# A change to a kernel

A Trainium2 kernel in raw Bass. Each change is traced through the code before it is run; then its result is given, and at the end why.

## The inputs

From the reference program:

~~~python
kernel_name = 'mk_decoder_preln_d2_seqx_r8_97f2d3'
~~~

The reference program's inputs, by name, type and shape:

~~~text
x: float32 [64, 128, 128]
ctx_1024: float32 [64, 77, 128]
mask_Bx1x1xS2_bk0: bool [64, 1, 1, 77]
L0_attn_Wq: float32 [8, 128, 16]
L0_attn_bq: float32 [8, 16]
L0_attn_Wk: float32 [8, 128, 16]
L0_attn_bk: float32 [8, 16]
L0_attn_Wv: float32 [8, 128, 16]
L0_attn_bv: float32 [8, 16]
L0_attn_Wc2q: float32 [8, 16, 8]
L0_attn_bc2q: float32 [8, 8]
L0_attn_Wo: float32 [128, 128]
L0_attn_bo: float32 [128]
L0_attn_g1: float32 [128]
L0_attn_beta1: float32 [128]
L0_attn_g2: float32 [128]
L0_attn_beta2: float32 [128]
L0_attn_W1: float32 [128, 512]
L0_attn_b1: float32 [512]
L0_attn_Wm: float32 [512, 8]
L0_attn_bm: float32 [8]
L0_attn_Wqo: float32 [8, 512]
L0_attn_bqo: float32 [512]
L0_attn_W2: float32 [512, 128]
L0_attn_b2: float32 [128]
L0_xattn_Wq: float32 [128, 128]
L0_xattn_bq: float32 [128]
L0_xattn_Wk: float32 [128, 128]
L0_xattn_bk: float32 [128]
L0_xattn_Wv: float32 [128, 128]
L0_xattn_bv: float32 [128]
L0_xattn_Wo: float32 [128, 128]
L0_xattn_bo: float32 [128]
L0_ffn_router_w: float32 [8, 128]
L0_ffn_gate_w: float32 [8, 352, 128]
L0_ffn_up_w: float32 [8, 352, 128]
L0_ffn_down_w: float32 [8, 128, 352]
L1_attn_wq_w: float32 [128, 128]
L1_attn_wq_b: float32 [128]
L1_attn_wk_w: float32 [128, 128]
L1_attn_wk_b: float32 [128]
L1_attn_wv_w: float32 [128, 128]
L1_attn_wv_b: float32 [128]
L1_attn_wo_w: float32 [128, 128]
L1_attn_wo_b: float32 [128]
L1_xattn_Wq: float32 [128, 128]
L1_xattn_bq: float32 [128]
L1_xattn_Wk: float32 [128, 128]
L1_xattn_bk: float32 [128]
L1_xattn_Wv: float32 [128, 128]
L1_xattn_bv: float32 [128]
L1_xattn_Wc: float32 [128, 128]
L1_xattn_bc: float32 [128]
L1_ffn_w1: float32 [512, 128]
L1_ffn_b1: float32 [512]
L1_ffn_w2: float32 [128, 512]
L1_ffn_b2: float32 [128]
~~~

## The kernel

This version passes the check below. Parts that the changes do not touch are left out, as marked.

~~~python
import math
from contextlib import ExitStack
import numpy as np
import concourse.bass as bass
from concourse import mybir
F32 = mybir.dt.float32
BF16 = mybir.dt.bfloat16
ALU = mybir.AluOpType
ACT = mybir.ActivationFunctionType
AX = mybir.AxisListType
P = 128
D = 128
S = 128
GB = 4
T = GB * S
LN_EPS = 1e-5
H16, HD8 = 16, 8
TERMS = 6
ROWS = HD8 * TERMS
HALF = 64
MASKED = -(2.0 ** 100)
def wait(eng, sem, value):
    if isinstance(value, int) and value <= 0:
        return
    eng.wait_ge(sem, value)
def wait_apart(eng, sem, value, waits_met):
# ... lines 27 to 37 stand in the diff
                iteration(3 * r + (first + j), (first + j) % 3)
    else:
        for g in range(first, first + 3 * rounds):
            iteration(g, g % 3)
    for g in range(first + 3 * rounds, n_groups + after):
# ... lines 43 to 48 stand in the diff
    NK = GB * TK
    chunks = [(0, 6), (6, 12), (12, 16)] if cross else [(0, 4), (4, 8), (8, 12), (12, 16)]
    NCH = len(chunks)
    PAIRS = H16 // 2
    ctx = ExitStack()
    with ctx:
        def sb(n, shape, dt=F32):
            return ctx.enter_context(nc.sbuf_tensor(f"{name}_{n}", shape, dt))
        def ps(n, shape):
            return ctx.enter_context(nc.psum_tensor(f"{name}_{n}", shape, F32))
        def sem(n):
            return nc.alloc_semaphore(f"{name}_{n}")
        wq, wk, wv, wo = (sb(n, [D, D]) for n in ("wq", "wk", "wv", "wo"))
        bq, bk = sb("bq", [D, 1]), sb("bk", [D, 1])
        bqs = sb("bqs", [D, 1])
# ... lines 64 to 69 stand in the diff
        rstd = sb("rstd", [P, GB])
        xn = sb("xn", [P, GB, D])
        xnT = sb("xnT", [D, T])
        qf, kf = sb("qf", [D, T]), sb("kf", [D, NK])
        r1q, r1k = sb("r1q", [D, T]), sb("r1k", [D, NK])
        q3, k3 = sb("q3", [D, 3, T], BF16), sb("k3", [D, 3, NK], BF16)
        V9 = sb("V9", [P, 3, GB, H16, HD8 + 1])
        negm = sb("negm", [P, 2, H16, GB])
        mT = sb("mT", [GB * H16, 2, S], BF16)
        PR = sb("PR", [P, GB, H16, S])
        rs = sb("rs", [P, 2, H16])
# ... lines 81 to 87 stand in the diff
        if mask == "given":
            mask_u8 = sb("mask_u8", [1, n_groups * NK], mybir.dt.uint8)
            mask_bf = sb("mask_bf", [1, n_groups * NK], BF16)
# ... lines 91 to 101 stand in the diff
        pool_set = sem("pool_set")
        setup = sem("setup")
        ones_in = sem("ones_in")
        ctx_in = sem("ctx_in")
        bn_done, stats, var_ready, rstd_ready, xn_ready = (sem(n) for n in ("bn_done", "stats", "var_ready", "rstd_ready", "xn_ready"))
        xnT_ps, xnT_sb, cT_ps, cT_sb = (sem(n) for n in ("xnT_ps", "xnT_sb", "cT_ps", "cT_sb"))
        q_ps, q_sb, k_ps, k_sb, v_ps, v_sb = (sem(n) for n in ("q_ps", "q_sb", "k_ps", "k_sb", "v_ps", "v_sb"))
        q_split, k_split, q_written, k_written, q_stacked, k_stacked = (sem(n) for n in ("q_split", "k_split", "q_written", "k_written", "q_stacked", "k_stacked"))
        mask_row = sem("mask_row")
        s1_ps, s1_max = sem("s1_ps"), sem("s1_max")
        m_ps, m_sb, m_written, m_stacked = (sem(n) for n in ("m_ps", "m_sb", "m_written", "m_stacked"))
        s2_ps, p_sb = sem("s2_ps"), sem("p_sb")
        o_ps, o_rs, o_sb, oT_ps, oT_sb, y_ps, x_biased, x_out = (sem(n) for n in ("o_ps", "o_rs", "o_sb", "oT_ps", "oT_sb", "y_ps", "x_biased", "x_out"))
        N_WEIGHTS = 8
        N_SETUP = 5 if mask == "given" else 4
        Q_READS = 4
        K_READS = 4 if mask else 2
        with nc.Block() as block:
            @block.sync
            def _(sp):
                for dst, src in ((wq, w["wq"]), (wk, w["wk"]), (wv, w["wv"]), (wo, w["wo"]), (bq, w["bq"]), (bk, w["bk"])):
                    sp.dma_start(dst[:, :], src).then_inc(weights_in, 16)
                for dst, src in ((bv, w["bv"]), (bo, w["bo"])):
                    sp.dma_start(dst[:, :], src.broadcast_to([P, D])).then_inc(weights_in, 16)
# ... lines 126 to 174 stand in the diff
                nc.gpsimd.memset(eps[:, :], LN_EPS).then_inc(pool_set, 1)
                nc.gpsimd.memset(zero2[:, :], 0.0).then_inc(setup, 1)
                wait(pool, pool_set, 2)
                if mask == "given":
                    wait(pool, ones_in, 16)
                    nc.gpsimd.tensor_scalar(mask_bf[:, :], mask_u8[:, :], MASKED, 0.0, ALU.mult, ALU.add).then_inc(setup, 1)
                wait(pool, weights_in, 16 * N_WEIGHTS)
                def split(first, full, rest, parts, done, g):
                    wait(pool, first, 2 * g + 2)
                    nc.gpsimd.tensor_tensor(rest[:, :], full[:, :], parts[:, 0, :], ALU.subtract).then_inc(done, 1)
                    nc.gpsimd.tensor_tensor(parts[:, 1, :], full[:, :], parts[:, 0, :], ALU.subtract).then_inc(done, 1)
# ... lines 186 to 193 stand in the diff
                        wait(pool, stats, a + 1)
                        nc.gpsimd.tensor_tensor(vare[:, :], mv[:, :, 1], eps[:, :], ALU.add).then_inc(var_ready, 1)
                        wait(pool, var_ready, a + 1)
                        nc.gpsimd.tensor_tensor(rstd[:, :], vare[:, :], minus_half[:, :], ALU.pow).then_inc(rstd_ready, 1)
                    if does(g, 0, n_groups):
# ... lines 199 to 208 stand in the diff
                scale = 1.0 / math.sqrt(HD8)
                nc.scalar.activation(bqs[:, :], bq[:, :], ACT.Copy, scale=scale).then_inc(setup, 1)
                wait(act, setup, N_SETUP)
                def exps(g, b):
                    for h in range(2):
                        n = 8 * g + 2 * b + h
                        wait(act, s2_ps, n + 1)
                        if h == 0 and b % 2 == 0:
# ... lines 217 to 242 stand in the diff
                        nc.scalar.activation(k3[:, 0, :], mB[:, 0:NK], ACT.Identity, bias=bk[:, 0:1], scale=1.0).then_inc(k_sb, 1)
                        nc.scalar.activation(kf[:, :], mB[:, 0:NK], ACT.Identity, bias=bk[:, 0:1], scale=1.0).then_inc(k_sb, 1)
# ... lines 245 to 254 stand in the diff
                nc.vector.memset(V9[:, :, :, :, HD8:HD8 + 1], 1.0).then_inc(setup, 1)
                wait(dve, weights_in, 16 * N_WEIGHTS)
                def maxima(g, b):
                    for c, (h0, h1) in enumerate(chunks):
                        n = NCH * (GB * g + b) + c
                        wait(dve, s1_ps, n + 1)
                        if b == 0 and c == 0:
                            wait(dve, m_ps, g)
                        nc.vector.tensor_reduce(negm[:, 0, h0:h1, b],
                                                s1[(NCH * b + c) % 2][:, 0:(h1 - h0) * TK].rearrange("p (h t) -> p h t", t=TK),
                                                axis=AX.X, op=ALU.max, negate=True).then_inc(s1_max, 1)
                def heads_out(g, j):
# ... lines 267 to 273 stand in the diff
                    nc.vector.tensor_tensor(On[:, 2 * j:2 * j + 2, :, :].rearrange("p b h e -> p (b h) e"),
                                            bank[:, :, :, 0:HD8].rearrange("p b h e -> p (b h) e"),
# ... lines 276 to 297 stand in the diff
                        for b in range(GB):
# ... lines 299 to 308 stand in the diff
                        wait(dve, m_ps, g + 2)
                        wait(dve, m_written, 32 * (g + 1))
                        nc.vector.tensor_copy(mT[:, 0, :], mA[0:GB * H16, 0:S]).then_inc(m_sb, 1)
                        wait(dve, m_sb, 2 * (g + 1) + 1)
# ... lines 313 to 331 stand in the diff
                wait(pe, weights_in, 16 * N_WEIGHTS)
                wait(pe, setup, N_SETUP)
                def scores_rows(g, k, b):
                    if b == 0:
                        wait(pe, q_stacked, 16 * Q_READS * (g + 1))
                        wait(pe, k_stacked, 16 * K_READS * (g + 1))
                    for c, (h0, h1) in enumerate(chunks):
                        n = NCH * (GB * g + b) + c
                        wait(pe, s1_max, n - 1)
                        for h in range(h0, h1):
                            last = nc.tensor.matmul(s1[(NCH * b + c) % 2][:, (h - h0) * TK:(h - h0 + 1) * TK],
                                                    QST[:, k, h, b * S:(b + 1) * S], KST[:, k, h // 2, b * TK:(b + 1) * TK],
                                                    start=True, stop=True)
                        last.then_inc(s1_ps, 1)
                def scores_keys(g, k, b):
                    if b == 0:
                        wait(pe, m_stacked, 32 * (g + 1))
                    for h in range(2):
                        n = 8 * g + 2 * b + h
                        wait(pe, p_sb, n - 1)
                        for j in range(4):
                            pair = 4 * h + j
                            last = nc.tensor.matmul(s2[h][0:TK, 2 * j:2 * j + 2, :], KST[:, k, pair, b * TK:(b + 1) * TK],
                                                    QST[:, k, 2 * pair:2 * pair + 2, b * S:(b + 1) * S], start=True, stop=True)
                        last.then_inc(s2_ps, 1)
                def values(g, k, j):
                    bank = (mA if j == 0 else mB)[:, 0:2 * H16 * (HD8 + 1)].rearrange("p (b h e) -> p b h e", b=2, h=H16)
                    wait(pe, v_sb, g + 1)
                    for b in range(2):
                        bb = 2 * j + b
                        wait(pe, p_sb, 8 * g + 2 * bb + 2)
                        for h in range(H16):
# ... lines 364 to 377 stand in the diff
                        if isinstance(g, int) and g < 1:
                            wait(pe, q_sb, 2 * a)
                            wait(pe, m_sb, 2 * (g + 1))
# ... lines 381 to 444 stand in the diff
QMAX = 127.0
CLIP = 1e-5
def ternary_ffn(nc, env, n_groups, w):
    x, ident = env["x"], env["ident"]
    ctx = ExitStack()
    with ctx:
        def sb(n, shape, dt=F32):
            return ctx.enter_context(nc.sbuf_tensor(f"ffn_{n}", shape, dt))
        def ps(n, shape, dt=F32):
            return ctx.enter_context(nc.psum_tensor(f"ffn_{n}", shape, dt))
# ... lines 455 to 465 left out
        stat6 = sb("stat6", [P, GB, 6])
# ... lines 467 to 472 left out
        vare2, spare = sb("vare2", [P, GB]), sb("spare", [P, 1])
        out1, out2 = sb("out1", [P, 3, GB]), sb("out2", [P, 3, GB])
        big1, int1 = sb("big1", [P, GB, D]), sb("int1", [P, GB, D], BF16)
        int1T = sb("int1T", [D, 3, T], BF16)
# ... lines 477 to 482 left out
        xT_bank = ps("xT", [P, T], BF16)
# ... lines 484 to 488 left out
        bn_done, stats, var_ready, rstd_ready, xn_done, q1_ready, r1_ready, chain1, int1_ready, xT_ps, xT_sb = (
            sem(n) for n in ("bn_done", "stats", "var_ready", "rstd_ready", "xn_done", "q1_ready", "r1_ready", "chain1", "int1_ready", "xT_ps", "xT_sb"))
# ... lines 491 to 493 left out
        t_ps, t_sb, y_ps, x_biased, x_out = (sem(n) for n in ("t_ps", "t_sb", "y_ps", "x_biased", "x_out"))
        with nc.Block() as block:
            @block.sync
            def _(sp):
                sp.dma_start(w1f[:, :], w["w1"]).then_inc(weights_in, 16)
                sp.dma_start(w2f[:, :, :], w["w2"].rearrange("(c p) n -> p c n", p=P)).then_inc(weights_in, 16)
                sp.dma_start(b1[:, :], w["b1"].broadcast_to([P, FF])).then_inc(weights_in, 16)
                sp.dma_start(b2[:, :], w["b2"].broadcast_to([P, D])).then_inc(weights_in, 16)
                wait(sp, weights_in, 64)
            @block.gpsimd
            def _(pool):
# ... lines 505 to 508 left out
                def iteration(g, k):
# ... lines 510 to 524 left out
                    if does(g, 0, n_groups):
                        wait(pool, xn_done, g + 1)
                        xg = x[:, bass.ds(GB * g, GB), :]
# ... lines 528 to 538 left out
            def _(act):
                wait(act, weights_in, 64)
                def iteration(g, k):
                    a, b = g + 2, g + 1
                    A, B, C = does(g, 2, n_groups), does(g, 1, n_groups), does(g, 0, n_groups)
# ... lines 544 to 567 left out
            def _(dve):
# ... lines 569 to 597 left out
                def iteration(g, k):
                    a, b, ka, kb = g + 2, g + 1, (k + 2) % 3, (k + 1) % 3
                    A, B, C = does(g, 2, n_groups), does(g, 1, n_groups), does(g, 0, n_groups)
# ... lines 601 to 623 left out
                    if A:
                        wait(dve, rstd_ready, a + 1)
                        for j in range(GB):
                            last = nc.vector.tensor_scalar(xn[:, j, :], x[:, bass.ds(GB * a + j, 1), :].rearrange("p o c -> p (o c)"),
# ... lines 628 to 632 left out
                        factors(r1_ready, m1, r1, a1, i1, f1, out1, ka, 0, chain1, a)
                        for j in range(GB):
                            last = nc.vector.tensor_scalar(big1[:, j, :], xn[:, j, :], f1[:, j:j + 1], MAGIC, ALU.mult, ALU.add)
# ... lines 636 to 639 left out
                    if B:
                        wait(dve, max2, b + 1)
                        factors(r2_ready, m2, r2, a2, i2, f2, out2, kb, 1, chain2, b)
                        for j in range(GB):
                            last = nc.vector.tensor_scalar(big2[:, j, :], hid[:, j, :], f2[:, j:j + 1], MAGIC, ALU.mult, ALU.add)
# ... lines 645 to 647 left out
                        nc.vector.tensor_scalar(int2[:, kb, :, :], big2[:, :, :], MAGIC, QMAX, ALU.subtract, ALU.min).then_inc(int2_ready, 1)
                    if C:
                        wait(dve, x_biased, g + 1)
                        wait(dve, y_ps, GB * g + GB)
                        for j in range(GB):
                            xj = x[:, bass.ds(GB * g + j, 1), :].rearrange("p o c -> p (o c)")
                            last = nc.vector.scalar_tensor_tensor(xj, y_bank[:, j, :], out2[:, k, j:j + 1], xj, ALU.mult, ALU.add)
                        last.then_inc(x_out, 1)
                groups_loop(dve, n_groups, iteration)
                wait(dve, x_out, n_groups)
            @block.tensor
            def _(pe):
# ... lines 660 to 664 left out
                def iteration(g, k):
                    a, b, ka, kb = g + 2, g + 1, (k + 2) % 3, (k + 1) % 3
                    A, B, C = does(g, 2, n_groups), does(g, 1, n_groups), does(g, 0, n_groups)
                    for j in range(GB):
                        if B:
# ... lines 670 to 672 left out
                            nc.tensor.matmul(h_bank[j % 2][:, :], int1T[:, kb, j * S:(j + 1) * S], w1i[:, :], start=True, stop=True).then_inc(h_ps, 1)
                        if C:
# ... lines 675 to 681 left out
                            if j == 0:
                                wait(pe, x_out, g)
                            for c in range(FCH):
                                last = nc.tensor.matmul(y_bank[:, j, :], int2T[:, j % 2, c * P:(c + 1) * P], w2i[:, c, :], start=(c == 0), stop=(c == FCH - 1))
                            last.then_inc(y_ps, 1)
                    if A:
                        wait(pe, int1_ready, a + 1)
                        wait(pe, xT_sb, a)
                        for j in range(GB):
# ... lines 691 to 700 stand in the diff
    ctx = ExitStack()
    with ctx:
        def sb(n, shape, dt=F32):
            return ctx.enter_context(nc.sbuf_tensor(f"comp_{n}", shape, dt))
# ... lines 705 to 716 left out
        with nc.Block() as block:
            @block.sync
            def _(sp):
# ... lines 720 to 722 left out
                for dst, src in ((b1, q["b1"]), (bqo, q["bqo"])):
                    for c in range(CH):
                        sp.dma_start(dst[:, c:c + 1], src[c * P:(c + 1) * P].unsqueeze(1)).then_inc(loaded, 16)
                sp.dma_start(bm[:, :], q["bm"].unsqueeze(0).broadcast_to([P, NQ])).then_inc(loaded, 16)
                sp.dma_start(b2[:, :], q["b2"].unsqueeze(0).broadcast_to([P, D])).then_inc(loaded, 16)
# ... lines 728 to 735 left out
            def _(dve):
                nc.vector.memset(env["w_out"][:, :, :], 0.0).then_inc(zeroed, 1)
                wait(dve, loaded, 16 * 17)
                nc.vector.tensor_copy(b1w[:, :, :], b1[:, :].unsqueeze(2).broadcast_to([P, CH, P])).then_inc(spread, 1)
                nc.vector.tensor_copy(bqow[:, :, :], bqo[:, :].unsqueeze(2).broadcast_to([P, CH, P])).then_inc(spread, 1)
                wait(dve, product, 4)
                nc.vector.tensor_copy(env["w_in"][:, :], banks[0][:, 0:NQ]).then_inc(read, 1)
                nc.vector.tensor_tensor(env["b_in"][:, :], banks[1][:, 0:NQ], bm[:, :], ALU.add).then_inc(read, 1)
                nc.vector.tensor_tensor(env["b_out"][:, :], banks[3][:, 0:D], b2[:, :], ALU.add).then_inc(read, 1)
# ... lines 745 to 755 left out
def quantum_block(nc, env, n_groups, q):
    x, ident = env["x"], env["ident"]
    H, HD, NQ = 8, 16, 8
# ... lines 759 to 763 left out
    with ctx:
        def sb(n, shape, dt=F32):
            return ctx.enter_context(nc.sbuf_tensor(f"a0_{n}", shape, dt))
        def ps(n, shape):
            return ctx.enter_context(nc.psum_tensor(f"a0_{n}", shape, F32))
# ... lines 769 to 771 left out
        env.update(w_in=sb("w_in", [D, NQ]), b_in=sb("b_in", [P, NQ]), w_out=sb("w_out", [P, GB, D]), b_out=sb("b_out", [P, D]))
        quantum_composites(nc, env, q)
        wq, wk, wv, wo, wc, blocks = (sb(n, [D, D]) for n in ("wq", "wk", "wv", "wo", "wc", "blocks"))
        bq, bk, bc = sb("bq", [D, 1]), sb("bk", [D, 1]), sb("bc", [D, 1])
        bv, bo, g1, beta1, g2, beta2 = (sb(n, [P, D]) for n in ("bv", "bo", "g1", "beta1", "g2", "beta2"))
# ... lines 777 to 781 left out
        xnT = sb("xnT", [D, T])
# ... lines 783 to 791 left out
        oT, resid, r, x1, x1b, x1T, y, yh = (sb(n, [P, GB, D]) for n in ("oT", "resid", "r", "x1", "x1b", "x1T", "y", "yh"))
# ... lines 793 to 796 left out
        pt_b, o_b, mA, mB = ps("pt_b", [P, 4, S]), ps("o_b", [P, GB, H, HD]), ps("mA", [P, 512]), ps("mB", [P, 512])
# ... lines 798 to 809 left out
        N = n_groups
        def loop(eng, iteration):
            groups_loop(eng, N, iteration, after=2)
        with nc.Block() as block:
            @block.sync
            def _(sp):
# ... lines 816 to 828 left out
                def iteration(g, k):
                    a, b, ka, kb = g + 2, g + 1, (k + 2) % 3, (k + 1) % 3
# ... lines 831 to 856 left out
                nc.vector.tensor_copy(spare[:, :], norm["stat6"][:, 0, 0:1])
# ... lines 858 to 864 left out
            spare = sb("spare", [P, 1])
            @block.gpsimd
            def _(pool):
# ... lines 868 to 880 left out
                def iteration(g, k):
                    a, d, e, ka = g + 2, g - 1, g - 2, (k + 2) % 3
# ... lines 883 to 900 left out
                    if does(g, -2, N):
# ... lines 902 to 906 left out
                        xg = x[:, bass.ds(GB * e, GB), :]
# ... lines 908 to 918 left out
            def _(act):
# ... lines 920 to 927 left out
                def iteration(g, k):
                    a, b, d, e, ka = g + 2, g + 1, g - 1, g - 2, (k + 2) % 3
                    A, B, C, DD, E = (does(g, s, N) for s in (2, 1, 0, -1, -2))
# ... lines 931 to 1000 left out
            def _(dve):
# ... lines 1002 to 1025 left out
                def iteration(g, k):
                    a, b, d, e, ka = g + 2, g + 1, g - 1, g - 2, (k + 2) % 3
                    A, B, C, DD, E = (does(g, s, N) for s in (2, 1, 0, -1, -2))
# ... lines 1029 to 1034 left out
                        nc.vector.tensor_copy(spare[:, :], norms[0]["stat6"][:, 0, 0:1])
# ... lines 1036 to 1121 left out
            def _(pe):
# ... lines 1123 to 1152 left out
                def iteration(g, k):
                    a, b, d, e, ka, kb = g + 2, g + 1, g - 1, g - 2, (k + 2) % 3, (k + 1) % 3
                    A, B, C, DD, E = (does(g, s, N) for s in (2, 1, 0, -1, -2))
# ... lines 1156 to 1242 left out
EXPERTS, INNER = 8, 352
def experts(nc, env, n_groups, w):
    x, ident = env["x"], env["ident"]
# ... lines 1246 to 1249 left out
    N = n_groups
    ctx = ExitStack()
    with ctx:
        def sb(n, shape, dt=F32):
            return ctx.enter_context(nc.sbuf_tensor(f"moe_{n}", shape, dt))
        def ps(n, shape, dt=F32):
            return ctx.enter_context(nc.psum_tensor(f"moe_{n}", shape, dt))
# ... lines 1257 to 1264 left out
        stat6, mv, vare, rstd, spare = sb("stat6", [P, GB, 6]), sb("mv", [P, GB, 2]), sb("vare", [P, GB]), sb("rstd", [P, GB]), sb("spare", [P, 1])
        xn = sb("xn", [P, GB, D])
        xnT = sb("xnT", [D, 3, T])
        top, score, first = sb("top", [P, GB]), sb("score", [P, GB, EXPERTS]), sb("first", [P, GB])
# ... lines 1269 to 1276 left out
        weights_in, consts, bn_done, stats, var_ready, rstd_ready, xn_ready = (
            sem(n) for n in ("weights_in", "consts", "bn_done", "stats", "var_ready", "rstd_ready", "xn_ready"))
        xnT_ps, xnT_sb, logits_ps, top_sb, score_sb, first_sb, chosen_sb, chosen_ps, chosenT_sb = (
            sem(n) for n in ("xnT_ps", "xnT_sb", "logits_ps", "top_sb", "score_sb", "first_sb", "chosen_sb", "chosen_ps", "chosenT_sb"))
        pick_ps, mine_sb, g_ps, u_ps, gated_sb, hid_sb, d_ps, yT_sb, y_ps, x_out = (
            sem(n) for n in ("pick_ps", "mine_sb", "g_ps", "u_ps", "gated_sb", "hid_sb", "d_ps", "yT_sb", "y_ps", "x_out"))
        N_WEIGHTS = 3 + CH
        with nc.Block() as block:
# ... lines 1285 to 1308 left out
            def _(act):
                wait(act, weights_in, 16 * N_WEIGHTS)
                def iteration(g, k):
                    a, ka = g + 1, (k + 1) % 3
                    A, B = does(g, 1, N), does(g, 0, N)
# ... lines 1314 to 1334 left out
            def _(dve):
# ... lines 1336 to 1342 left out
                def iteration(g, k):
                    a, ka = g + 1, (k + 1) % 3
                    A, B = does(g, 1, N), does(g, 0, N)
# ... lines 1346 to 1395 left out
            def _(pe):
# ... lines 1397 to 1408 left out
                def iteration(g, k):
                    a, ka = g + 1, (k + 1) % 3
                    A, B = does(g, 1, N), does(g, 0, N)
# ... lines 1412 to 1454 left out
    x, ident = env["x"], env["ident"]
# ... lines 1456 to 1474 left out
    QST, KST = env["QST"], env["KST"]
# ... lines 1476 to 1513 left out
def plain_phase(nc, env, n_groups, name, a, names, cross, mask):
    wq, bq, wk, bk, wv, bv, wo, bo = names
# ... lines 1516 to 1521 left out
    with ctx:
        env = dict(env)
        env["QST"] = ctx.enter_context(nc.sbuf_tensor(f"{name}_QST", [P, 3, H16, T], BF16))
        env["KST"] = ctx.enter_context(nc.sbuf_tensor(f"{name}_KST", [P, 3, H16 // 2, T], BF16))
# ... lines 1526 to 1532 left out
            "ident": ctx.enter_context(nc.sbuf_tensor("ident", [P, P], F32)),
        }
        n_groups = n_seqs // GB
# ... lines 1536 to 1584 left out
~~~

## The check

Each version is built for the chip and then run in the instruction-level simulator with its race detector on. The run must end, and the outputs must be finite and agree with the reference within bounds. A version can fail by a data race, a semaphore race, a deadlock, NaN or inf, wrong values, a read of memory that it has not written, or a refusal by the build. The simulator fills memory that was never written with NaN and refuses most reads of bytes that still belong to an earlier tile.

## Change 1, to the kernel above

~~~diff
--- before.py
+++ after.py
@@ -27,11 +27,11 @@
     wait(eng, sem, value)
     if not isinstance(value, int):
         eng.sem_inc(waits_met, 1)
-def groups_loop(eng, n_groups, iteration, after=0):
-    first = 3 if after else 2
-    for g in range(-2, first):
+def groups_loop(eng, n_groups, iteration, ahead=2, after=0):
+    first = max(2, 1 + after)
+    for g in range(-ahead, first):
         iteration(g, g % 3)
-    rounds = (n_groups - 2 - first) // 3
+    rounds = max(0, (n_groups - ahead - first) // 3)
     if rounds > 1:
         with eng.Fori(0, rounds) as r:
             for j in range(3):
@@ -43,6 +43,10 @@
         iteration(g, g % 3)
 def does(g, ahead, n_groups):
     return not isinstance(g, int) or 0 <= g + ahead < n_groups
+def before(g, ahead, n_groups):
+    return min(max(g + ahead, 0), n_groups) if isinstance(g, int) else g + ahead
+def through(g, ahead, n_groups):
+    return before(g + 1, ahead, n_groups)
 def plain_attention(nc, env, name, n_groups, cross, w, mask):
     x, ident, QST, KST = env["x"], env["ident"], env["QST"], env["KST"]
     TK = 77 if cross else S
@@ -64,6 +68,7 @@
         bv, bo = sb("bv", [P, D]), sb("bo", [P, D])
         stat6 = sb("stat6", [P, GB, 6])
         mv = sb("mv", [P, GB, 2])
+        spare = sb("spare", [P, 1])
         vare = sb("vare", [P, GB])
         minus_half = sb("minus_half", [P, GB])
         eps = sb("eps", [P, GB])
@@ -81,7 +86,7 @@
         On = sb("On", [P, GB, H16, HD8])
         oT = sb("oT", [D, T])
         zero2 = sb("zero2", [2, T], BF16)
-        mrow = sb("mrow", [1, T], BF16) if mask == "zero_key" else None
+        mrow = sb("mrow", [1, 3, T], BF16) if mask == "zero_key" else None
         if cross:
             cx = sb("cx", [TK, GB, D])
             cT = sb("cT", [D, NK])
@@ -91,11 +96,11 @@
         s1 = [ps(f"s1{i}", [P, 512]) for i in range(2)]
         s2 = [ps(f"s2{i}", [P, 8, S]) for i in range(2)]
         mA, mB = ps("mA", [P, 512]), ps("mB", [P, 512])
-        Dq = nc.dram_tensor(f"{name}_Dq", [D, TERMS, T], BF16, kind="Internal").ap()
-        Dk = nc.dram_tensor(f"{name}_Dk", [D, TERMS, NK], BF16, kind="Internal").ap()
+        Dq = [nc.dram_tensor(f"{name}_Dq{i}", [D, TERMS, T], BF16, kind="Internal").ap() for i in range(3)]
+        Dk = [nc.dram_tensor(f"{name}_Dk{i}", [D, TERMS, NK], BF16, kind="Internal").ap() for i in range(3)]
         Dm = nc.dram_tensor(f"{name}_Dm", [H16, 2, GB, S], BF16, kind="Internal").ap()
-        Dq_rows = Dq.rearrange("(g p i) r n -> p (i r) g n", p=2, i=HD8)
-        Dk_rows = Dk.rearrange("(g p i) r n -> p (i r) g n", p=2, i=HD8)
+        Dq_rows = [t.rearrange("(g p i) r n -> p (i r) g n", p=2, i=HD8) for t in Dq]
+        Dk_rows = [t.rearrange("(g p i) r n -> p (i r) g n", p=2, i=HD8) for t in Dk]
         Dm_rows = Dm.rearrange("(g p) j b s -> p j g (b s)", p=2)
         weights_in = sem("weights_in")
         sp_waits_met = sem("sp_waits_met")
@@ -126,49 +131,49 @@
                 if mask == "given":
                     sp.dma_start(mask_u8[:, :], w["mask"]).then_inc(ones_in, 16)
                 def iteration(g, k):
-                    a, ka, kb = g + 2, (k + 2) % 3, (k + 1) % 3
+                    a, r, b, ka, kr, kb = g + 3, g + 2, g + 1, k, (k + 2) % 3, (k + 1) % 3
                     if does(g, 2, n_groups):
-                        wait_apart(sp, q_split, 3 * a + 3, sp_waits_met)
-                        sp.dma_start(Dq[:, 0:3, :], q3[:, 0:1, :].broadcast_to([D, 3, T])).then_inc(q_written, 16)
-                        sp.dma_start(Dq[:, 3:5, :], q3[:, 1:2, :].broadcast_to([D, 2, T])).then_inc(q_written, 16)
-                        sp.dma_start(Dq[:, 5:6, :], q3[:, 2:3, :]).then_inc(q_written, 16)
+                        wait_apart(sp, s2_ps, 8 * g, sp_waits_met)
+                        wait_apart(sp, q_stacked, 16 * Q_READS * r, sp_waits_met)
+                        wait_apart(sp, q_written, 48 * r + 48, sp_waits_met)
+                        for p in range(2):
+                            row = HALF * p
+                            sp.dma_start(QST[row:row + ROWS, kr, p::2, :], Dq_rows[kr][p]).then_inc(q_stacked, 16)
+                            sp.dma_start(QST[row + ROWS:row + ROWS + 2, kr, p::2, :],
+                                         zero2[:, :].unsqueeze(1).broadcast_to([2, PAIRS, T])).then_inc(q_stacked, 16)
+                        wait_apart(sp, k_stacked, 16 * K_READS * r, sp_waits_met)
+                        wait_apart(sp, k_written, 48 * r + 48, sp_waits_met)
+                        if mask == "zero_key":
+                            wait_apart(sp, mask_row, r + 1, sp_waits_met)
+                        for p in range(2):
+                            row = HALF * p
+                            sp.dma_start(KST[row:row + ROWS, kr, :, 0:NK], Dk_rows[kr][p]).then_inc(k_stacked, 16)
+                            if mask:
+                                src = mrow[:, kr, :] if mask == "zero_key" else mask_bf[:, bass.ds(NK * r, NK)]
+                                sp.dma_start(KST[row + ROWS + 2:row + ROWS + 3, kr, :, 0:NK],
+                                             src.unsqueeze(1).broadcast_to([1, PAIRS, NK])).then_inc(k_stacked, 16)
                     if does(g, 1, n_groups):
-                        wait_apart(sp, m_sb, 2 * (g + 1) + 2, sp_waits_met)
+                        wait_apart(sp, m_sb, 2 * b + 2, sp_waits_met)
                         for j in range(2):
                             sp.dma_start(Dm[:, j, :, :], mT[:, j, :]).then_inc(m_written, 16)
-                    if does(g, 2, n_groups):
-                        wait_apart(sp, s2_ps, 8 * g, sp_waits_met)
-                        wait_apart(sp, q_stacked, 16 * Q_READS * a, sp_waits_met)
-                        wait_apart(sp, q_written, 48 * a + 48, sp_waits_met)
+                        wait_apart(sp, m_stacked, 32 * b, sp_waits_met)
+                        wait_apart(sp, m_written, 32 * b + 32, sp_waits_met)
                         for p in range(2):
-                            r = HALF * p
-                            sp.dma_start(QST[r:r + ROWS, ka, p::2, :], Dq_rows[p]).then_inc(q_stacked, 16)
-                            sp.dma_start(QST[r + ROWS:r + ROWS + 2, ka, p::2, :],
-                                         zero2[:, :].unsqueeze(1).broadcast_to([2, PAIRS, T])).then_inc(q_stacked, 16)
-                    if does(g, 1, n_groups):
-                        wait_apart(sp, m_stacked, 32 * (g + 1), sp_waits_met)
-                        wait_apart(sp, m_written, 32 * (g + 1) + 32, sp_waits_met)
-                        for p in range(2):
-                            r = HALF * p + ROWS
-                            sp.dma_start(QST[r:r + 2, kb, p::2, :], Dm_rows[p]).then_inc(m_stacked, 16)
-                    if does(g, 2, n_groups):
+                            row = HALF * p + ROWS
+                            sp.dma_start(QST[row:row + 2, kb, p::2, :], Dm_rows[p]).then_inc(m_stacked, 16)
+                    if does(g, 3, n_groups):
+                        wait_apart(sp, q_split, 3 * a + 3, sp_waits_met)
+                        wait_apart(sp, q_stacked, 16 * Q_READS * (a - 2), sp_waits_met)
+                        sp.dma_start(Dq[ka][:, 0:3, :], q3[:, 0:1, :].broadcast_to([D, 3, T])).then_inc(q_written, 16)
+                        sp.dma_start(Dq[ka][:, 3:5, :], q3[:, 1:2, :].broadcast_to([D, 2, T])).then_inc(q_written, 16)
+                        sp.dma_start(Dq[ka][:, 5:6, :], q3[:, 2:3, :]).then_inc(q_written, 16)
                         wait_apart(sp, k_split, 3 * a + 3, sp_waits_met)
-                        sp.dma_start(Dk[:, 0:3, :], k3[:, 0:3, :]).then_inc(k_written, 16)
-                        sp.dma_start(Dk[:, 3:5, :], k3[:, 0:2, :]).then_inc(k_written, 16)
-                        sp.dma_start(Dk[:, 5:6, :], k3[:, 0:1, :]).then_inc(k_written, 16)
-                        if mask == "zero_key":
-                            wait_apart(sp, mask_row, a + 1, sp_waits_met)
-                        wait_apart(sp, k_stacked, 16 * K_READS * a, sp_waits_met)
-                        wait_apart(sp, k_written, 48 * a + 48, sp_waits_met)
-                        for p in range(2):
-                            r = HALF * p
-                            sp.dma_start(KST[r:r + ROWS, ka, :, 0:NK], Dk_rows[p]).then_inc(k_stacked, 16)
-                            if mask:
-                                src = mrow[:, :] if mask == "zero_key" else mask_bf[:, bass.ds(NK * a, NK)]
-                                sp.dma_start(KST[r + ROWS + 2:r + ROWS + 3, ka, :, 0:NK],
-                                             src.unsqueeze(1).broadcast_to([1, PAIRS, NK])).then_inc(k_stacked, 16)
+                        wait_apart(sp, k_stacked, 16 * K_READS * (a - 2), sp_waits_met)
+                        sp.dma_start(Dk[ka][:, 0:3, :], k3[:, 0:3, :]).then_inc(k_written, 16)
+                        sp.dma_start(Dk[ka][:, 3:5, :], k3[:, 0:2, :]).then_inc(k_written, 16)
+                        sp.dma_start(Dk[ka][:, 5:6, :], k3[:, 0:1, :]).then_inc(k_written, 16)
                 wait(sp, setup, N_SETUP)
-                groups_loop(sp, n_groups, iteration)
+                groups_loop(sp, n_groups, iteration, ahead=3, after=1)
             @block.gpsimd
             def _(pool):
                 nc.gpsimd.memset(minus_half[:, :], -0.5).then_inc(pool_set, 1)
@@ -186,8 +191,8 @@
                     wait(pool, done, 3 * g + 2)
                     nc.gpsimd.tensor_tensor(parts[:, 2, :], rest[:, :], parts[:, 1, :], ALU.subtract).then_inc(done, 1)
                 def iteration(g, k):
-                    a = g + 2
-                    if does(g, 2, n_groups):
+                    a = g + 3
+                    if does(g, 3, n_groups):
                         if cross:
                             wait(pool, cT_ps, a)
                             pool.dma_start(cx[:, :, :], w["context"][bass.ds(GB * a, GB), :, :].rearrange("b t c -> t b c")).then_inc(ctx_in, 16)
@@ -199,10 +204,10 @@
                         wait(pool, xn_ready, g + 1)
                         xg = x[:, bass.ds(GB * g, GB), :]
                         nc.gpsimd.tensor_tensor(xg, xg, bo[:, :].unsqueeze(1).broadcast_to([P, GB, D]), ALU.add).then_inc(x_biased, 1)
-                    if does(g, 2, n_groups):
+                    if does(g, 3, n_groups):
                         split(q_sb, qf, r1q, q3, q_split, a)
                         split(k_sb, kf, r1k, k3, k_split, a)
-                groups_loop(pool, n_groups, iteration)
+                groups_loop(pool, n_groups, iteration, ahead=3, after=1)
             @block.scalar
             def _(act):
                 wait(act, weights_in, 16 * N_WEIGHTS)
@@ -217,26 +222,30 @@
                             wait(act, o_ps, 2 * g - 1 + b // 2)
                         nc.scalar.activation(PR[0:TK, b, 8 * h:8 * h + 8, :], s2[h][0:TK, :, :], ACT.Exp).then_inc(p_sb, 1)
                 def iteration(g, k):
-                    a = g + 2
-                    A, C = does(g, 2, n_groups), does(g, 0, n_groups)
-                    if C:
-                        exps(g, 0)
+                    a = g + 3
+                    A, C, OUT = does(g, 3, n_groups), does(g, 0, n_groups), does(g, -1, n_groups)
+                    if OUT:
+                        wait(act, oT_ps, g)
+                        wait(act, y_ps, g - 1)
+                        nc.scalar.activation(oT[:, :], mA[:, :], ACT.Copy).then_inc(oT_sb, 1)
                     if A:
                         wait(act, xnT_ps, a + 1)
                         wait(act, v_ps if not cross else q_ps, a)
                         nc.scalar.activation(xnT[:, :], mA[:, :], ACT.Copy).then_inc(xnT_sb, 1)
-                        if cross:
-                            wait(act, cT_ps, a + 1)
-                            wait(act, v_ps, a)
-                            nc.scalar.activation(cT[:, :], mB[:, 0:NK], ACT.Copy).then_inc(cT_sb, 1)
+                    if C:
+                        exps(g, 0)
+                    if A and cross:
+                        wait(act, cT_ps, a + 1)
+                        wait(act, v_ps, a)
+                        nc.scalar.activation(cT[:, :], mB[:, 0:NK], ACT.Copy).then_inc(cT_sb, 1)
+                    if C:
+                        exps(g, 1)
+                    if A:
                         wait(act, q_ps, a + 1)
                         wait(act, q_split, 3 * a)
                         wait(act, q_written, 48 * a)
                         nc.scalar.activation(q3[:, 0, :], mA[:, :], ACT.Identity, bias=bqs[:, 0:1], scale=scale).then_inc(q_sb, 1)
                         nc.scalar.activation(qf[:, :], mA[:, :], ACT.Identity, bias=bqs[:, 0:1], scale=scale).then_inc(q_sb, 1)
-                    if C:
-                        exps(g, 1)
-                    if A:
                         wait(act, k_ps, a + 1)
                         wait(act, k_split, 3 * a)
                         wait(act, k_written, 48 * a)
@@ -245,10 +254,7 @@
                     if C:
                         exps(g, 2)
                         exps(g, 3)
-                        wait(act, oT_ps, g + 1)
-                        wait(act, y_ps, g)
-                        nc.scalar.activation(oT[:, :], mA[:, :], ACT.Copy).then_inc(oT_sb, 1)
-                groups_loop(act, n_groups, iteration)
+                groups_loop(act, n_groups, iteration, ahead=3, after=1)
             @block.vector
             def _(dve):
                 nc.vector.memset(negm[:, 1, :, :], 0.0).then_inc(setup, 1)
@@ -267,7 +273,8 @@
                     bank = (mA if j == 0 else mB)[:, 0:2 * H16 * (HD8 + 1)].rearrange("p (b h e) -> p b h e", b=2, h=H16)
                     n = 2 * g + j
                     wait(dve, o_ps, n + 1)
-                    wait(dve, oT_ps, g)
+                    if j == 0:
+                        wait(dve, oT_ps, g)
                     wait(dve, o_sb, n)
                     nc.vector.reciprocal(rs[:, :, :], bank[:, :, :, HD8]).then_inc(o_rs, 1)
                     wait(dve, o_rs, n + 1)
@@ -276,22 +283,32 @@
                                             rs[:, :, :].rearrange("p b h -> p (b h)").unsqueeze(2).broadcast_to([P, 2 * H16, HD8]),
                                             ALU.mult).then_inc(o_sb, 1)
                 def iteration(g, k):
-                    a, ka = g + 2, (k + 2) % 3
-                    A, B, C = does(g, 2, n_groups), does(g, 1, n_groups), does(g, 0, n_groups)
-                    if A:
+                    a, r, ka, kr = g + 3, g + 2, k, (k + 2) % 3
+                    A, R, B, C, OUT = (does(g, stage, n_groups) for stage in (3, 2, 1, 0, -1))
+                    if A:
+                        wait(dve, stats, a)
                         for b in range(GB):
                             last = nc.vector.bn_stats(stat6[:, b, :], x[:, bass.ds(GB * a + b, 1), :].rearrange("p o c -> p (o c)"))
                         last.then_inc(bn_done, 1)
                         wait(dve, bn_done, a + 1)
                         wait(dve, rstd_ready, a)
-                    if B:
-                        maxima(g + 1, 0)
-                    if A:
+                        nc.vector.tensor_copy(spare[:, :], stat6[:, 0, 0:1])
                         for b in range(GB):
                             last = nc.vector.bn_aggr(mv[:, b, :], stat6[:, b, :])
                         last.then_inc(stats, 1)
                     if B:
+                        maxima(g + 1, 0)
+                    if OUT:
+                        heads_out(g - 1, 1)
+                    if B:
                         maxima(g + 1, 1)
+                    if R:
+                        wait(dve, v_ps, r + 1)
+                        wait(dve, o_ps, 2 * g)
+                        nc.vector.tensor_tensor(V9[0:TK, kr, :, :, 0:HD8],
+                                                mB[0:TK, :].rearrange("p (b h e) -> p b h e", b=GB, h=H16),
+                                                bv[0:TK, :].rearrange("p (h e) -> p h e", h=H16).unsqueeze(1).broadcast_to([TK, GB, H16, HD8]),
+                                                ALU.add).then_inc(v_sb, 1)
                     if A:
                         wait(dve, rstd_ready, a + 1)
                         wait(dve, xnT_ps, a)
@@ -299,10 +316,15 @@
                             last = nc.vector.tensor_scalar(xn[:, b, :], x[:, bass.ds(GB * a + b, 1), :].rearrange("p o c -> p (o c)"),
                                                            mv[:, b, 0:1], rstd[:, b:b + 1], ALU.subtract, ALU.mult)
                         last.then_inc(xn_ready, 1)
+                    if OUT:
+                        wait(dve, y_ps, g)
+                        wait(dve, x_biased, g)
+                        xg = x[:, bass.ds(GB * (g - 1), GB), :]
+                        nc.vector.tensor_tensor(xg, mB[:, :].rearrange("p (b c) -> p b c", b=GB), xg, ALU.add).then_inc(x_out, 1)
                     if A and mask == "zero_key":
                         wait(dve, xnT_sb, a + 1)
-                        wait(dve, k_stacked, 16 * K_READS * a)
-                        nc.vector.tensor_scalar(mrow[:, :], xnT[0:1, :], 0.0, MASKED, ALU.is_equal, ALU.mult).then_inc(mask_row, 1)
+                        wait(dve, k_stacked, 16 * K_READS * (a - 2))
+                        nc.vector.tensor_scalar(mrow[:, ka, :], xnT[0:1, :], 0.0, MASKED, ALU.is_equal, ALU.mult).then_inc(mask_row, 1)
                     if B:
                         maxima(g + 1, 2)
                         maxima(g + 1, 3)
@@ -313,19 +335,7 @@
                         nc.vector.tensor_tensor(mT[:, 1, :], mA[0:GB * H16, 0:S], mT[:, 0, :], ALU.subtract).then_inc(m_sb, 1)
                     if C:
                         heads_out(g, 0)
-                    if A:
-                        wait(dve, v_ps, a + 1)
-                        nc.vector.tensor_tensor(V9[0:TK, ka, :, :, 0:HD8],
-                                                mB[0:TK, :].rearrange("p (b h e) -> p b h e", b=GB, h=H16),
-                                                bv[0:TK, :].rearrange("p (h e) -> p h e", h=H16).unsqueeze(1).broadcast_to([TK, GB, H16, HD8]),
-                                                ALU.add).then_inc(v_sb, 1)
-                    if C:
-                        heads_out(g, 1)
-                        wait(dve, y_ps, g + 1)
-                        wait(dve, x_biased, g + 1)
-                        xg = x[:, bass.ds(GB * g, GB), :]
-                        nc.vector.tensor_tensor(xg, mB[:, :].rearrange("p (b c) -> p b c", b=GB), xg, ALU.add).then_inc(x_out, 1)
-                groups_loop(dve, n_groups, iteration)
+                groups_loop(dve, n_groups, iteration, ahead=3, after=1)
                 wait(dve, x_out, n_groups)
             @block.tensor
             def _(pe):
@@ -364,14 +374,33 @@
                             last = nc.tensor.matmul(bank[:, b, h, :], PR[0:TK, bb, h, :], V9[0:TK, k, bb, h, :], start=True, stop=True)
                     last.then_inc(o_ps, 1)
                 def iteration(g, k):
-                    a, ka, kb = g + 2, (k + 2) % 3, (k + 1) % 3
-                    A, B, C = does(g, 2, n_groups), does(g, 1, n_groups), does(g, 0, n_groups)
+                    a, r, kr, kb = g + 3, g + 2, (k + 2) % 3, (k + 1) % 3
+                    A, R, B, C, OUT = (does(g, stage, n_groups) for stage in (3, 2, 1, 0, -1))
                     if B:
                         scores_rows(g + 1, kb, 0)
-                    if C:
-                        scores_keys(g, k, 0)
+                    wait(pe, k_sb, 2 * before(g, 3, n_groups))
+                    wait(pe, x_out, before(g, -2, n_groups))
+                    if OUT:
+                        values(g - 1, kr, 1)
                     if B:
                         scores_rows(g + 1, kb, 1)
+                    if OUT:
+                        wait(pe, o_sb, 2 * g)
+                        for b in range(GB):
+                            last = nc.tensor.transpose(mA[:, b * S:(b + 1) * S], On[:, b, :, :].rearrange("p h e -> p (h e)"), ident[:, :])
+                        last.then_inc(oT_ps, 1)
+                    if R:
+                        src = cT if cross else xnT
+                        wait(pe, o_sb, 2 * g)
+                        for b in range(GB):
+                            last = nc.tensor.matmul(mB[0:TK, b * D:(b + 1) * D], src[:, b * TK:(b + 1) * TK], wv[:, :], start=True, stop=True)
+                        last.then_inc(v_ps, 1)
+                    if OUT:
+                        wait(pe, oT_sb, g)
+                        wait(pe, v_sb, through(g, 2, n_groups))
+                        for b in range(GB):
+                            last = nc.tensor.matmul(mB[:, b * D:(b + 1) * D], oT[:, b * S:(b + 1) * S], wo[:, :], start=True, stop=True)
+                        last.then_inc(y_ps, 1)
                     if A:
                         wait(pe, xn_ready, a + 1)
                         wait(pe, oT_sb, g)
@@ -381,64 +410,42 @@
                         for b in range(GB):
                             last = nc.tensor.transpose(mA[:, b * S:(b + 1) * S], xn[:, b, :], ident[:, :])
                         last.then_inc(xnT_ps, 1)
+                    if C:
+                        scores_keys(g, k, 0)
+                    if A:
+                        wait(pe, x_out, g)
+                        wait(pe, v_sb, r + 1)
                         if cross:
                             wait(pe, ctx_in, 16 * (a + 1))
-                            wait(pe, x_out, g)
-                            if isinstance(g, int) and g < 1:
-                                wait(pe, v_sb, a)
                             for b in range(GB):
                                 last = nc.tensor.transpose(mB[:, b * TK:(b + 1) * TK], cx[:, b, :], ident[0:TK, 0:TK])
                             last.then_inc(cT_ps, 1)
-                    if A:
-                        wait(pe, xnT_sb, a + 1)
-                        nc.tensor.matmul(mA[:, :], wq[:, :], xnT[:, :], start=True, stop=True).then_inc(q_ps, 1)
                     if B:
                         scores_rows(g + 1, kb, 2)
                     if C:
                         scores_keys(g, k, 1)
                     if A:
+                        wait(pe, xnT_sb, a + 1)
+                        nc.tensor.matmul(mA[:, :], wq[:, :], xnT[:, :], start=True, stop=True).then_inc(q_ps, 1)
+                    if B:
+                        scores_rows(g + 1, kb, 3)
+                    if A:
                         if cross:
                             wait(pe, cT_sb, a + 1)
-                        else:
-                            wait(pe, x_out, g)
-                            if isinstance(g, int) and g < 1:
-                                wait(pe, v_sb, a)
                         nc.tensor.matmul(mB[:, 0:NK], wk[:, :], (cT if cross else xnT)[:, :], start=True, stop=True).then_inc(k_ps, 1)
                     if B:
-                        scores_rows(g + 1, kb, 3)
                         if A:
                             wait(pe, q_sb, 2 * a + 2)
+                        wait(pe, oT_sb, g)
                         wait(pe, s1_max, NCH * GB * (g + 2))
                         nc.tensor.transpose(mA[:, 0:S], negm[:, :, :, :].rearrange("p r h b -> p (r h b)"), ident[:, :]).then_inc(m_ps, 1)
                     if C:
-                        if B:
-                            wait(pe, m_sb, 2 * (g + 1) + 2)
-                        else:
-                            wait(pe, oT_sb, g)
+                        scores_keys(g, k, 2)
+                        wait(pe, m_sb, 2 * through(g, 1, n_groups))
+                        wait(pe, oT_sb, g)
                         values(g, k, 0)
-                        scores_keys(g, k, 2)
-                    if A:
-                        wait(pe, k_sb, 2 * a + 2)
-                        src = cT if cross else xnT
-                        for b in range(GB):
-                            last = nc.tensor.matmul(mB[0:TK, b * D:(b + 1) * D], src[:, b * TK:(b + 1) * TK], wv[:, :], start=True, stop=True)
-                        last.then_inc(v_ps, 1)
-                    if C:
                         scores_keys(g, k, 3)
-                        if A:
-                            wait(pe, v_sb, a + 1)
-                        else:
-                            wait(pe, x_out, g)
-                        values(g, k, 1)
-                        wait(pe, o_sb, 2 * g + 2)
-                        for b in range(GB):
-                            last = nc.tensor.transpose(mA[:, b * S:(b + 1) * S], On[:, b, :, :].rearrange("p h e -> p (h e)"), ident[:, :])
-                        last.then_inc(oT_ps, 1)
-                        wait(pe, oT_sb, g + 1)
-                        for b in range(GB):
-                            last = nc.tensor.matmul(mB[:, b * D:(b + 1) * D], oT[:, b * S:(b + 1) * S], wo[:, :], start=True, stop=True)
-                        last.then_inc(y_ps, 1)
-                groups_loop(pe, n_groups, iteration)
+                groups_loop(pe, n_groups, iteration, ahead=3, after=1)
 MAGIC = 1.5 * 2.0 ** 23
 FF = 512
 FCH = FF // P
@@ -691,10 +698,6 @@
                             last = nc.tensor.transpose(xT_bank[:, j * S:(j + 1) * S], int1[:, j, :], identb[:, :])
                         last.then_inc(xT_ps, 1)
                 groups_loop(pe, n_groups, iteration)
-def before(g, ahead, n_groups):
-    return min(max(g + ahead, 0), n_groups) if isinstance(g, int) else g + ahead
-def through(g, ahead, n_groups):
-    return before(g + 1, ahead, n_groups)
 def quantum_composites(nc, env, q):
     QFF, NQ = 512, 8
     CH = QFF // P
~~~

### Trace

1. The diff, hunk by hunk.
 - `groups_loop` gains `ahead`; `first = max(2, 1 + after)`; rounds are clamped at 0.
 - `before`/`through` move up in the file, bodies unchanged.
 - `spare` [P,1] is added; `mrow` becomes [1,3,T]; `Dq`/`Dk` become three DRAM buffers each.
 - SP: stacking is for r=g+2 (slot kr), max rows for b=g+1, writes for a=g+3 (slot ka=k).
 - Pool: a=g+3.
 - ACT: the `oT` copy moves to the next iteration (OUT, group g-1), ahead of `xnT`.
 - DVE: `heads_out(g-1,1)` and `x_out` for g-1 move forward one iteration.
 - PE: `values(g-1,kr,1)`, `oT` and y move likewise, over banks mA and mB.

2. Loop ranges. With ahead=3 and after=1, first=2 and the head runs g=-3..1. The Fori covers g up to at most n-4, so a is at most n-1. The tail reaches g=n. Calls with after=2 still get first=3, and default calls get 2. Residues agree, since 3r does not change g%3. This closes.

3. Are the slots right? a=g+3 has slot k, r=g+2 has (k+2)%3, b has (k+1)%3, and group g-1 also has (k+2)%3. So r reuses the slots of g-1. SP waits `s2_ps, 8 * g` before writing QST/KST, so all score reads of g-1 are complete. DVE waits `o_ps, 2 * g` before V9, which covers `values(g-1,...,1)`. Closed by those lines.

4. DRAM buffers. Write a into `Dq[ka]` waits `q_stacked, 16 * Q_READS * (a - 2)`, so reads of group a-3 have finished. The reads of r follow `q_written, 48 * r + 48`, and group r+1 is issued only later on the same queue, so no later DMA can fill that count. Stacking r waits for all earlier stacks first, so lower thresholds are not met by mixed increments. The same holds for k. `mrow[:, ka, :]` waits on k_stacked for a-2 groups, covering a-3. Closed.

5. Do the engines deadlock in a middle iteration g? PE does scores_rows(g+1,0), `values(g-1,1)` (p_sb from the prior ACT iteration), then scores_rows(g+1,1). DVE does maxima 0, heads_out(g-1,1), maxima 1: the same order. PE transposes On and increments oT_ps to g; ACT's first act waits that and gives oT_sb g. V waits o_sb 2g; DVE adds it and gives v_sb g+3; y waits `through(g,2)`=g+3. DVE makes xn, PE transposes it, ACT copies xnT after v_ps a (already issued), and DVE's mask follows. ACT exps 0, then cT, exps 1, q, k, exps 2 and 3 meet PE's keys 0, cT, keys 1, q, k, keys 2 and 3 in that order. SP stacks r before waiting for m_sb of b, which needs b's stacking from the previous iteration. No cycle appears. Head trip g=-3: A only; waits at zero or below are skipped.

6. SBUF side. stat6 is read by bn_aggr only after `bn_done`; `spare` copies an already written element and serves as one intervening Vector operation. On[0:2] is overwritten after `oT_ps, g`. On[2:4] for g-1 comes after heads_out(g-1,0), which waited oT_ps g-1 on the same queue. `rs` is held by `o_sb, n`. oT is overwritten after y_ps g-1. xnT for a waits v_ps a, and earlier q and k matmuls precede V in PE order. xn waits xnT_ps. These close.

7. Bank mA. On transposes after `o_sb, 2 * g`, xn transposes after `oT_sb, g`, q after `xnT_sb`, negm after q_sb and oT_sb, `values(g,0)` after m_sb and oT_sb. In the tail the last two still wait oT_sb g. Closed.

8. Bank mB, in PE order: `values(g-1,1)`, V of r, y of g-1, cT if cross, k of a. V waits o_sb 2g (heads_out has read). y waits v_sb. k waits `x_out, g`. `values` waits `k_sb, 2 * before(g, 3, n_groups)`, i.e. 2a, so k of a-1 was read. Is the previous y, of group g-2, read by DVE before `values(g-1,1)` overwrites it? The x_out increment of group g-2 raises the count to g-1. The line is `wait(pe, x_out, before(g, -2, n_groups))`, which asks only g-2. One short.

9. Does another line cover the missing count? While A holds in iteration g-1, `wait(pe, x_out, g)` there gives g-1. Covered for every middle trip. For g=n-2, A was false in iteration n-3, but B held: PE waited `m_sb, 2 * through(g,1)`, and DVE increments m_sb after its x_out in that iteration. The Trainium skill's VectorE queue is strict FIFO, and the kernel uses a last increment for preceding operations. Covered. For g=n-1, iteration n-2 has b=n-1, and m_sb reaches 2n after x_out of n-3. Covered.

10. The last trip, g=n. PE writes `values(n-1,kr,1)` into mB columns 0..287. The previous y there is group n-2, read in DVE iteration n-1 by `nc.vector.tensor_tensor(xg, mB[:, :]...)`, count n-1. PE's wait asks x_out n-2. In iteration n-1 A, R and B are false, so the k wait is absent; `m_sb, 2 * through(n-1,1)` clamps to 2n, already met in iteration n-2. `o_sb, 2(n-1)` is heads_out(n-2,1), before that read in DVE order. `v_sb` n comes from iteration n-3.

11. Can ACT supply the order indirectly? `values(n-1,1)` waits p_sb up to 8n. exps wait s2_ps and o_ps, both PE. ACT's oT copy waits oT_ps and y_ps, both PE. m_stacked stems from m_sb of iteration n-2. `values(n-1,0)` waits oT_sb, v_sb and p_sb. heads_out(n-1,0) follows x_out on DVE, but PE waits for its o_sb only after `values(n-1,1)`. No path from the final-but-one x_out to the write is printed; the body of `values` is fully printed up to its matmul.

12. Consequence: a DVE read of mB and a PE write of mB, same bank and partitions, with no order. The Trainium skill's PSUM page says a TensorE write against a VectorE read on one bank and quadrant must be semaphore-guarded. In time the read probably lands earlier, as PE has all of group n-1's keys in between, so values would often be right; a detector working by ordering still reports it.

13. Remaining: mrow grows by 2 KiB per partition; the space total cannot be formed. Forecast: a data race on mB in the last trip, since `before(g, -2, ...)` is one too low and nothing else covers g=n. The doubt is whether the detector reports an order that timing usually satisfies.

Verdict before the run: it fails with a data race (chance of passing: 24 in 100).

### Result

The version failed with a data race.

~~~text
PsumBankConflict: PSUM bank conflict (core 0): PE WRITE(x0_mB) and the earlier DVE READ(x0_mB) both use PSUM bank 7, partitions 0-31, and nothing orders them: the earlier instruction is DVE instruction #1977 and engine PE is only synchronized with DVE instructions through #1976.
Prior Instruction I-9074 : DVE TensorTensor wait:S[x0_x_biased]>=15 out=[dt.float32@x_set+7168:[[8192, 128], [1, 512]]] in=[dt.float32@x0_mB_set:[[512, 128], [1, 512]], dt.float32@x_set+7168:[[8192, 128], [1, 512]]] op=AluOpType.add  update:S[x0_x_out]++1
Current Instruction I-11558 :  PE Matmult wait:S[x0_p_sb]>=126 out=[dt.float32@x0_mB_set:[[512, 128], [1, 9]]] in=[dt.float32@x0_V9_set+288:[[1728, 77], [1, 9]], dt.float32@x0_PR_set+4096:[[8192, 77], [1, 128]]] start_tensor_calc=True stop_tensor_calc=True tile_size=(128, 128) tile_position=(0, 0) 
~~~

## Trying a fix

Steps 8 to 10. The DVE TensorTensor waiting `x0_x_biased` >= 15 reads group 14's y; the PE Matmult waiting `x0_p_sb` >= 126 belongs to `values(15, kr, 1)`, so g = n = 16. `before(g, -2, n_groups)` asks 14; a repair must ask 15.

~~~diff
--- before.py
+++ after.py
@@ -380,5 +380,5 @@
                         scores_rows(g + 1, kb, 0)
                     wait(pe, k_sb, 2 * before(g, 3, n_groups))
-                    wait(pe, x_out, before(g, -2, n_groups))
+                    wait(pe, x_out, before(g, -1, n_groups))
                     if OUT:
                         values(g - 1, kr, 1)
~~~

The wait now asks g - 1, exactly the count that the read of group g-2 raises. DVE reaches that increment in iteration g-1 from y already issued by PE, so no cycle forms. The head clamps to zero, and Fori gets 3r + j + 1. No space is added. The other printed bank waits recount correctly at the tail. What remains is a fault in a later phase that the first stop hid. Chance of passing: 87 in 100.

The patched version passed the check.

The run confirms that the patched wait passes the check; the patched version was not run on a chip. The patch cures the fault: group 15's second values now wait for DVE's add of group 14. The stages stay moved, and only the order that the bank needs is added. On the earlier trips, where step 9 found other cover, the raised count asks for nothing new.

## Why change 1 failed

The deciding rule is the PSUM page of the Trainium skill: guard PSUM with semaphores by bank and quadrant. In the first kernel `wait(pe, v_sb, a + 1)` or `wait(pe, x_out, g)` stood before `values(g, k, 1)`, so DVE's add had always read the previous group's y by then. A real overlap would raise a collision and corrupt data on trn2; whether timing produces one was not run.

The trace in hindsight. Steps 8 to 11 decided it: the wait is one short, and only g=n lacks a cover.

Step 6 is false for the failing phase: "xnT for a waits v_ps a". The line is `wait(act, v_ps if not cross else q_ps, a)`, and the message's 77 partitions show that x0 is cross, so it waits `q_ps`. The conclusion still holds there, since only the q matmul reads `xnT` on PE. Step 5 makes the same slip in "ACT copies xnT after v_ps a"; the `q_ps` count that it really needs was issued in the previous iteration, so its finding of no cycle stands.

The first result settles step 12's and step 13's doubt: the checker goes by ordering, and reports the pair whatever the timing. The patched version passed, so no second fault was hidden from the check.

To carry over. When a pipeline moves the use of a shared PSUM bank into the next iteration, recount each semaphore threshold against the previous reader's increment. Do it separately for the tail trip, where the stages whose waits covered it earlier no longer run.
